# A change to a kernel

A Trainium2 kernel in raw Bass. Each change is traced through the code before it is run; then its result is given, and at the end why.

## The inputs

From the reference program:

~~~python
kernel_name = 'mk_lm_tower_d1_tok_ids256_r4_1c4cf9'
~~~

The reference program's inputs, by name, type and shape:

~~~text
x: int32 [8, 256]
L0_tok_byte_embed: float32 [64, 32]
L0_tok_channel_embed: float32 [4, 32]
L0_tok_start_token: float32 [32]
L0_tok_in_w: float32 [64, 32]
L0_tok_in_b: float32 [64]
L0_tok_conv_w: float32 [6, 64, 64, 3]
L0_tok_conv_b: float32 [6, 64]
L0_tok_pw_w: float32 [6, 64, 64]
L0_tok_pw_b: float32 [6, 64]
L0_tok_out1_w: float32 [64, 64]
L0_tok_out1_b: float32 [64]
L0_tok_out2_w: float32 [64, 64]
L0_tok_out2_b: float32 [64]
L0_attn_Q: float32 [8, 64, 64]
L0_attn_E: float32 [8, 64, 64]
L0_ffn_ln1_w: float32 [64]
L0_ffn_ln2_w: float32 [64]
L0_ffn_wq: float32 [64, 64]
L0_ffn_wk: float32 [32, 64]
L0_ffn_wv: float32 [32, 64]
L0_ffn_wo: float32 [64, 64]
L0_ffn_router_w: float32 [8, 64]
L0_ffn_w1: float32 [8, 170, 64]
L0_ffn_w2: float32 [8, 64, 170]
L0_ffn_w3: float32 [8, 170, 64]
~~~

## The kernel

This version passes the check below. Parts that the changes do not touch are left out, as marked.

~~~python
import concourse.bass as bass
from concourse import mybir
from contextlib import ExitStack
import numpy as np
B, T, C, V, EMB = 8, 256, 64, 64, 32
LAYERS, TAPS, PAD = 6, 3, 64
HEADS = 8
NH, NKV, HD = 4, 2, 16
NE, HID, MAIN = 8, 170, 128
REM = HID - MAIN
PAIRS, TILES, P = 4, 16, 128
CH = NE + NE // 2
NEG = -1e30
ATT_SCALE, FFN_SCALE, HH_SCALE = 64.0, 16.0, 4.0
def tower(nc, x, tcn_w, tcn_b, out2_b, emb, in_b, attn_q, attn_e, qkv_w, wo_t, ln1, ln2, router,
# ... lines 16 to 22 left out
    with ctx:
# ... lines 24 to 34 left out
        qkT = early[0:96, 0:TILES * 6 * P // 2].bitcast(bf16).rearrange("p (g n t) -> p g n t", n=6, t=P)
# ... lines 36 to 54 left out
        L = sb("L", [P, TILES, V])
        h = sb("h", [P, TILES, V])
# ... lines 57 to 59 left out
        stat = sb("stat", [P, 16, TILES])
# ... lines 61 to 65 left out
        sTs = sb("sTs", [P, TILES, P], f16)
# ... lines 67 to 79 left out
        xf = sb("xf", [P, TILES, C])
        hx = sb("hx", [P, TILES, C])
# ... lines 82 to 88 left out
        hTs = sb("hTs", [P, TILES, P], f16)
        rope = sb("rope", [P, 4, 96])
        rot = sb("rot", [P, 4, 96])
        qst = sb("qst", [P, 2, 4, 6, 6, HD], bf16)
        vaug = sb("vaug", [P, TILES, NKV, 32])
        nmx = sb("nmx", [P, TILES, NH])
# ... lines 95 to 98 left out
        rec = sb("rec", [P, TILES, NH])
# ... lines 100 to 105 left out
        rw = sb("rw", [P, NE])
        rwh = sb("rwh", [P, 2, NE], f16)
        w1s = sb("w1s", [P, CH, P])
        w1h = sb("w1h", [P, 2, CH, P], f16)
        w3h = sb("w3h", [P, 2, CH, P], f16)
        w2h = sb("w2h", [P, 2, NE, C], f16)
        w2xh = sb("w2xh", [P, 2, NE // 2, P], f16)
        w2in = hTs[:, :, :].rearrange("p a b -> p (a b)").bitcast(f32)
        w2s = w2in[:, 0:NE * C].rearrange("p (e c) -> p e c", c=C)
        w2x = w2in[:, NE * C:2 * NE * C].rearrange("p (k c) -> p k c", c=P)
        x2 = idx[:, :, :].rearrange("p a b -> p (a b)").bitcast(f32).rearrange("p (g c) -> p g c", c=C)
        fTs = onehot[:, :, :].rearrange("p a b -> p (a b)").bitcast(f16).rearrange("p (g c) -> p g c", c=P)
        lg = sb("lg", [P, 4, 4, NE])
        ge = sqr[:, 0, :, :].rearrange("p a (i j) -> p a i j", j=NE)
        gt = sqr[:, 1, :, :].rearrange("p a (i j) -> p a i j", j=NE)
        lowidx = sb("lowidx", [P, NE, NE])
        gate = sb("gate", [P, TILES, NE])
        sil = qT[:, :, 3, :]
        moe = qst[:, :, :, :, :, :].rearrange("p a b c d e -> p (a b c d e)")[:, 0:4 * 2 * NE * C].bitcast(f32) \
            .rearrange("p (a e c) -> p a e c", a=4, e=NE)
        fin = L
        names = ["ld_tok", "ld_emb", "ld_tcn0", "ld_tcn1", "ld_attn", "ld_ffn", "ld_w1", "ld_w3", "ld_w2", "stored",
                 "gchain", "consts", "memz", "bd_zero", "vchain", "embc_ready", "table_ps", "table_ready",
                 "onehot_ready", "emb_ps", "x_ready", "conv_ps", "hid_ready", "out_gelu", "pw_ps", "pw_gelu", "out1_ps",
                 "logits_ps", "logits_read", "lsub_ready", "exp_ready", "lsum_ready", "ln_ready", "var_ready", "rstd_ready",
# ... lines 131 to 137 stand in the diff
                 "mix_ready", "fin_ready", "wts_ready", "w1cast", "w2_scaled", "w2_cast", "hx_ready", "hi_ready", "lo_ready", "wt_zero_low", "wt_zero_high"]
        S = {n: sem(n) for n in names}
        QKV_BANK = (5, 5, 2, 0)
        STACK_B = {(0, 0): 6, (0, 1): 7, (1, 1): 8, (1, 2): 9, (2, 1): 10, (2, 2): 11, (4, 1): 12, (4, 2): 13,
                   (5, 0): 14, (5, 1): 15}
        GATE_STEPS = ((6, 7, 8), (12, 13, 14), (36, 37, 38), (39, 46, 47))
        def stack_bank(g):
            return g % 2 if g < 6 else 1
        block = ctx.enter_context(nc.Block())
        def xrows(half):
            return x[4 * half:4 * half + 4, 0:T - 1]
        @block.sync
        def _(sp):
            sp.dma_start(embp[0:EMB, :], emb[:, :]).then_inc(S["ld_emb"], 16)
            sp.dma_start(embp[EMB:EMB + 1, V:2 * V], in_b[:, :]).then_inc(S["ld_emb"], 16)
            for half in range(2):
                sp.dma_start(idx[64 * half:64 * half + 64, :, 1:T],
                             xrows(half).unsqueeze(0).to_broadcast([64, 4, T - 1])).then_inc(S["ld_tok"], 16)
            tw = tcn_w.rearrange("c (n o) -> c n o", o=C)
            for lo, hi, s in ((0, TAPS + 1, "ld_tcn0"), (TAPS + 1, NBLK, "ld_tcn1")):
                for half in range(2):
                    q = slice(64 * half, 64 * half + 64)
                    sp.dma_start(Wt[q, lo:hi, q], tw[:, lo:hi, :]).then_inc(S[s], 16)
                if lo == 0:
                    for half in range(2):
                        sp.dma_start(bt[64 * half:64 * half + 64, :], tcn_b[:, :]).then_inc(S[s], 16)
            sp.dma_start(b2bc[:, :], out2_b[:, :].to_broadcast([P, V])).then_inc(S["ld_tcn1"], 16)
            for half in range(2):
                q = slice(64 * half, 64 * half + 64)
                sp.dma_start(qw[q, :, :], attn_q.rearrange("c (a m) -> c a m", m=P)).then_inc(S["ld_attn"], 16)
            sp.dma_start(ew[:, :, :], attn_e.rearrange("(a two) j i -> (two j) a i", two=2)).then_inc(S["ld_attn"], 16)
            for half in range(2):
                q = slice(64 * half, 64 * half + 64)
# ... lines 171 to 179 left out
            for n_ in range(NH):
                sp.dma_start(wo_sb[32 * n_:32 * n_ + HD, C * n_:C * n_ + C],
                             wo_t[HD * n_:HD * n_ + HD, :]).then_inc(S["ld_ffn"], 16)
# ... lines 183 to 187 left out
            for n, (wm, wr, s) in enumerate(((w1m, w1r, "ld_w1"), (w3m, w3r, "ld_w3"))):
                if n:
                    sp.wait_ge(S["w1cast"], 1)
                for half in range(2):
                    q = slice(64 * half, 64 * half + 64)
# ... lines 193 to 196 left out
            for g in range(TILES):
# ... lines 198 to 200 left out
            sp.wait_ge(S["stored"], 16 * TILES)
        @block.gpsimd
        def _(pool):
            n = [0]
            def link(ins):
                n[0] += 1
                ins.then_inc(S["gchain"], 1)
                pool.wait_ge(S["gchain"], n[0])
            made = [0]
            def const(ins):
                made[0] += 1
                ins.then_inc(S["consts"], 1)
# ... lines 213 to 223 left out
            nc.gpsimd.affine_select(out=wo_sb[:, NH * C:NWO], in_=wo_sb[:, NH * C:NWO],
                                    compare_op=ALU.not_equal, fill=1.0, base=-HD, pattern=[[-32, NH]],
# ... lines 226 to 233 left out
            for half in range(2):
                q = slice(64 * half, 64 * half + 64)
# ... lines 236 to 255 left out
            def split(dst, src, ready):
                link(nc.gpsimd.tensor_copy(dst[:, :, 0, :], src))
                nc.gpsimd.tensor_tensor(dst[:, :, 1, :], src, dst[:, :, 0, :], ALU.subtract).then_inc(S[ready], 1)
            def inverse_root(dst, src, p, before, ready):
                g4 = slice(4 * p, 4 * p + 4)
                pool.wait_ge(S[before], p + 1)
                nc.gpsimd.tensor_tensor(stat[:, dst, g4], stat[:, src, g4], neghalf[:, 0:4], ALU.pow) \
# ... lines 263 to 270 left out
            def first_h(p):
                g4 = slice(4 * p, 4 * p + 4)
                pool.wait_ge(S["ln_ready"], 1)
                nc.gpsimd.tensor_tensor(h[:, g4, :], L[:, g4, :], stat[:, 1, g4].unsqueeze(2)
                                        .to_broadcast([P, 4, V]), ALU.subtract).then_inc(S["h_ready"], 1)
# ... lines 276 to 291 left out
            def head_sum(b):
                pool.wait_ge(S["ym_ready"], 2 * b + 2)
                m = ym[:, b % 2, :, :, :]
                link(nc.gpsimd.tensor_tensor(m[:, :, 0:2, :], m[:, :, 0:2, :], m[:, :, 2:4, :], ALU.add))
                link(nc.gpsimd.tensor_tensor(m[:, :, 0, :], m[:, :, 0, :], m[:, :, 1, :], ALU.add))
                nc.gpsimd.tensor_tensor(x2[:, 2 * b:2 * b + 2, :], m[:, :, 0, :], xf[:, 2 * b:2 * b + 2, :],
                                        ALU.add).then_inc(S["x2_ready"], 1)
                pool.wait_ge(S["x2_ready"], b + 1)
            def both_rows(p):
                g4 = slice(4 * p, 4 * p + 4)
                nc.gpsimd.tensor_tensor(hx[:, g4, :], h[:, g4, :], x2[:, g4, :], ALU.add).then_inc(S["hx_ready"], 1)
                pool.wait_ge(S["hx_ready"], p + 1)
            def low_part(u):
                v, i = u // 3, u % 3
                pool.wait_ge(S["hi_ready"], u + 1)
                if v >= 3:
                    pool.wait_ge(S["w2_ps"], 4 * (v - 2))
                nc.gpsimd.tensor_tensor(hhx[:, v % 3, 1, i, :], hh[:, u % RING, :], hhx[:, v % 3, 0, i, :],
                                        ALU.subtract).then_inc(S["lo_ready"], 1)
                pool.wait_ge(S["lo_ready"], u + 1)
            pool.wait_ge(S["w2_scaled"], 2)
            for i, (dst, src) in enumerate(((w2h, w2s), (w2xh, w2x))):
                link(nc.gpsimd.tensor_copy(dst[:, 0, :, :], src))
                nc.gpsimd.tensor_tensor(dst[:, 1, :, :], src, dst[:, 0, :, :], ALU.subtract).then_inc(S["w2_cast"], 1)
                pool.wait_ge(S["w2_cast"], i + 1)
# ... lines 317 to 322 stand in the diff
                                        ALU.subtract).then_inc(S["o_low"], 1)
                pool.wait_ge(S["o_low"], g + 1)
            for g in range(TILES):
                p, s = g // 4, g % 4
                if g:
# ... lines 328 to 334 stand in the diff
                if s == 2 and p:
                    square2_root(p - 1)
                if s == 3:
                    if p:
                        second_split(p - 1)
# ... lines 340 to 345 stand in the diff
                    square2_root(3)
                if b == 2:
                    second_split(3)
                if b in (5, 6, 8):
                    third_split((b - 4) // 2 if b > 5 else 0)
                if b in (3, 5, 7):
                    third_root((b - 3) // 2)
                head_sum(b - 1)
                if b % 2 == 0:
                    both_rows(b // 2 - 1)
            for u in range(PAIRS * CH):
                low_part(u)
                if u == 2:
                    third_root(PAIRS - 1)
                if u == 6:
                    third_split(PAIRS - 1)
        @block.scalar
        def _(act):
            def conv_gelu(l, p):
                act.wait_ge(S["conv_ps"], PAIRS * l + p + 1)
                if l:
                    act.wait_ge(S["pw_ps"], PAIRS * (l - 1) + p + 1)
                nc.scalar.activation(hid1[:, p, :], bank[p][:, 0:T], ACT.Gelu,
                                     bias=bt[:, l:l + 1]).then_inc(S["hid_ready"], 1)
            def pw_gelu(l, p):
# ... lines 371 to 404 left out
            def chunk_rows(p):
                act.wait_ge(S["s_ready"], p + 1)
                act.wait_ge(S["consts"], 9)
                for src in range(2):
                    for dst in range(2):
                        sq = slice(64 * src, 64 * src + 64)
                        dq = slice(64 * dst, 64 * dst + 64)
                        o = bdS[dq, 8 * p:8 * p + 8, dq].rearrange("p (a cc) i -> p a cc i", cc=2)[:, :, src, :]
                        r = nc.scalar.copy(o, s2[sq, p % 2, :, dst, :])
                r.then_inc(S["bdS_ready"], 1)
            def turned_rows(p):
                act.wait_ge(S["tr32_ps"], p + 1)
                for hf in range(2):
                    q = slice(64 * hf, 64 * hf + 64)
# ... lines 419 to 423 left out
            def outer_out(p):
                act.wait_ge(S["M_ps"], p + 1)
                for hf in range(2):
                    q = slice(64 * hf, 64 * hf + 64)
# ... lines 428 to 438 left out
                    act.wait_ge(S["o_low"], g - 1)
                nc.scalar.mul(oT[:, g % 2, :, :].rearrange("p a (cc t) -> p cc a t", cc=2),
                              bank[6][:, :].rearrange("p (cc a t) -> p cc a t", cc=2, a=4), 1.0 / ATT_SCALE) \
                    .then_inc(S["o_ready"], 1)
                act.wait_ge(S["o_ready"], g + 1)
                if g >= 2:
                    act.wait_ge(S["e_ps"], g - 1)
                nc.scalar.copy(oTx[:, g % 2, 0, :, :], oT[:, g % 2, :, :]).then_inc(S["o_high"], 1)
            def h_rows(p):
                act.wait_ge(S["trh_ps"], p + 1)
                nc.scalar.copy(hTs[:, 4 * p:4 * p + 4, :].rearrange("p a b -> p (a b)"),
                               bank[QKV_BANK[p]][:, 0:256].bitcast(f16)).then_inc(S["hTs_ready"], 1)
            def stacked(g):
                act.wait_ge(S["stk_ps"], g + 1)
                nc.scalar.copy(qkT[:, g, :, :].rearrange("p a b -> p (a b)"),
                               bank[stack_bank(g)][0:96, 0:384].bitcast(bf16)).then_inc(S["stk_ready"], 1)
            chunk_rows(0)
            turned_rows(0)
            outer_out(0)
            for a in range(4):
                q_out(0, a)
            exponentials(0)
            exponentials(1)
            for g in range(TILES):
                p, s = g // 4, g % 4
# ... lines 464 to 473 stand in the diff
                    chunk_rows(p + 1)
                if s == 0 and p >= 2:
                    h_rows(p - 2)
                if s == 1 and p + 1 < PAIRS:
                    turned_rows(p + 1)
                if s == 2 and p + 1 < PAIRS:
                    outer_out(p + 1)
                    for a in range(3):
                        q_out(p + 1, a)
                if p == PAIRS - 1:
                    stacked(s)
            def probs(b, u):
                act.wait_ge(S["p2_ps"], 3 * b + u + 1)
                if b >= 2:
                    act.wait_ge(S["y_ps"], b - 1)
                nc.scalar.activation(pT[:, b % 2, u, :], bank[5 + (3 * b + u) % 2][:, :],
                                     ACT.Exp).then_inc(S["exp2_ready"], 1)
            def y_rows(b):
                act.wait_ge(S["y_ps"], b + 1)
                if b >= 2:
                    act.wait_ge(S["wo_ps"], 2 * b - 2)
                nc.scalar.copy(yT[:, b % 2, :], bank[7][:, 0:T]).then_inc(S["yT_ready"], 1)
            def f_rows(p, b_):
                act.wait_ge(S["trf_ps"], p + 1)
                nc.scalar.copy(fTs[:, 4 * p:4 * p + 4, :].rearrange("p a b -> p (a b)"),
# ... lines 499 to 549 left out
        def _(dve):
            n = [0]
            def link(ins):
                n[0] += 1
                ins.then_inc(S["vchain"], 1)
                dve.wait_ge(S["vchain"], n[0])
# ... lines 556 to 561 left out
            for d in range(2):
                link(V_.tensor_scalar(embc[0:EMB, d, :], embp[0:EMB, 0:V], embp[0:EMB, 2 * V:2 * V + 1], None,
                                      ALU.add))
                link(V_.tensor_copy(inw2[:, d, :], embp[:, V:2 * V]))
            V_.tensor_tensor(startc[0:EMB, :], embp[0:EMB, 2 * V + 1:2 * V + 2], embp[0:EMB, 2 * V:2 * V + 1],
                             ALU.add).then_inc(S["embc_ready"], 1)
# ... lines 568 to 580 left out
            def residual(l, p):
                dve.wait_ge(S["pw_gelu"], PAIRS * l + p + 1)
                dve.wait_ge(S["conv_ps"], PAIRS * l + p + 1)
                V_.tensor_tensor(Xp[:, p, PAD:PAD + T], Xp[:, p, PAD:PAD + T], hid2[:, p, :], ALU.add) \
                    .then_inc(S["x_ready"], 1)
            def split16(hi, lo, src, scale, scratch):
                link(V_.tensor_scalar(scratch, src, scale, None, ALU.mult))
                link(V_.tensor_copy(hi, scratch))
                link(V_.tensor_tensor(lo, scratch, hi, ALU.subtract))
            def weights_setup(stage):
                if stage == 0:
# ... lines 592 to 595 left out
                    V_.tensor_tensor(ewx[:, 1, :, :], ew[:, :, :], ewx[:, 0, :, :], ALU.subtract) \
# ... lines 597 to 604 left out
                elif stage in (2, 3):
                    dve.wait_ge(S["ld_w1" if stage == 2 else "ld_w3"], 64)
                    dst = w1h if stage == 2 else w3h
                    link(V_.tensor_scalar(w1s[:, :, :], w1s[:, :, :], lns[:, 1:2], FFN_SCALE, ALU.mult, ALU.mult))
                    link(V_.tensor_copy(dst[:, 0, :, :], w1s[:, :, :]))
                    V_.tensor_tensor(dst[:, 1, :, :], w1s[:, :, :], dst[:, 0, :, :], ALU.subtract) \
# ... lines 611 to 622 left out
            def logits_out(p):
                g4 = slice(4 * p, 4 * p + 4)
                dve.wait_ge(S["logits_ps"], p + 1)
                (V_.tensor_tensor(L[:, g4, :].rearrange("p (hf tt) v -> p tt hf v", hf=2),
                                      bank[4 + p][:, 0:256].rearrange("p (tt hf v) -> p tt hf v", tt=2, hf=2),
                                      b2bc[:, :].unsqueeze(1).unsqueeze(1).to_broadcast([P, 2, 2, V]), ALU.add)
                 .then_inc(S["logits_read"], 1))
            def ln0_a(p):
                g4 = slice(4 * p, 4 * p + 4)
                dve.wait_ge(S["logits_read"], p + 1)
                link(V_.tensor_reduce(stat[:, 2, g4], L[:, g4, :], AX, ALU.max))
                V_.tensor_tensor(L[:, g4, :], L[:, g4, :], bc4(stat[:, 2, g4]), ALU.subtract) \
                    .then_inc(S["lsub_ready"], 1)
                dve.wait_ge(S["lsub_ready"], p + 1)
            def centre(p, src, c_, q_, at, ready):
                g4 = slice(4 * p, 4 * p + 4)
                link(V_.tensor_reduce(stat[:, 2, g4], src, AX, ALU.add))
                link(V_.scalar_tensor_tensor(c_, bc4(stat[:, 2, g4]), -1.0 / V, src, ALU.mult, ALU.add))
                link(V_.tensor_tensor(q_, c_, c_, ALU.mult))
                link(V_.tensor_reduce(stat[:, 9, g4], q_, AX, ALU.add))
                V_.tensor_scalar(stat[:, at, g4], stat[:, 9, g4], 1.0 / V, 1e-5, ALU.mult, ALU.add) \
# ... lines 644 to 646 left out
            def exp_sum(p):
                dve.wait_ge(S["exp_ready"], p + 1)
                V_.tensor_reduce(stat[:, 0, 4 * p:4 * p + 4], ex[:, p % 2, :, :], AX, ALU.add) \
                    .then_inc(S["lsum_ready"], 1)
            def ln0_c(p):
                g4 = slice(4 * p, 4 * p + 4)
# ... lines 653 to 668 left out
            def ln2_a(p):
                g4 = slice(4 * p, 4 * p + 4)
                dve.wait_ge(S["e_ps"], 4 * p + 4)
                dve.wait_ge(S["h_ready"], p + 1)
                V_.tensor_tensor(h[:, g4, :], h[:, g4, :], bank[7][:, 0:256].rearrange("p (a c) -> p a c", a=4),
                                 ALU.add).then_inc(S["h2_ready"], 1)
                dve.wait_ge(S["h2_ready"], p + 1)
            def ln2_b(p):
                if p:
                    dve.wait_ge(S["hr_ready"], p)
                centre(p, h[:, 4 * p:4 * p + 4, :], cenB[:, :, :], sqrB[:, :, :], 11, "var2_ready")
            def ln2_c(p):
                g4 = slice(4 * p, 4 * p + 4)
                dve.wait_ge(S["rstd2_ready"], p + 1)
                link(V_.tensor_tensor(xf[:, g4, :], cenB[:, :, :], bc4(stat[:, 12, g4]), ALU.mult))
                link(V_.tensor_tensor(stat[:, 10, g4], stat[:, 12, g4], stat[:, 12, g4], ALU.mult))
                link(V_.tensor_tensor(stat[:, 10, g4], stat[:, 10, g4], stat[:, 9, g4], ALU.mult))
                V_.tensor_scalar(stat[:, 5, g4], stat[:, 10, g4], 1.0 / V, 1e-6, ALU.mult, ALU.add) \
                    .then_inc(S["q1_ready"], 1)
            def ln2_d(p):
                g4 = slice(4 * p, 4 * p + 4)
                dve.wait_ge(S["rinv_ready"], p + 1)
                if p:
                    dve.wait_ge(S["hsplit_ready"], p)
                V_.tensor_tensor(hrB[:, :, :], xf[:, g4, :], bc4(stat[:, 6, g4]), ALU.mult) \
# ... lines 694 to 699 stand in the diff
                for d in range(2):
                    def half(ap, k):
                        return ap.rearrange("p a (n two e) -> p a n two e", two=2, e=8)[:, :, :, k, :]
                    link(V_.tensor_tensor(half(rot[:, :, :], d), half(qk, 1 - d), half(sin4[:, :, :], d), ALU.mult))
                dve.wait_ge(S["consts"], 13)
# ... lines 705 to 711 stand in the diff
                r6 = rope[:, :, :].rearrange("p a (n e) -> p a n e", e=HD)
                t6 = rot[:, :, :].rearrange("p a (n e) -> p a n e", e=HD)
                d_ = qst[:, p % 2, :, :, :, :]
                link(V_.tensor_copy(d_[:, :, :, 0, :], r6))
                link(V_.tensor_tensor(t6, r6, d_[:, :, :, 0, :], ALU.subtract))
                link(V_.tensor_copy(d_[:, :, 0:4, 3, :], t6[:, :, 0:4, :]))
                link(V_.tensor_copy(d_[:, :, 4:6, 1, :], t6[:, :, 4:6, :]))
                V_.tensor_tensor(d_[:, :, 0:4, 5, :], t6[:, :, 0:4, :], d_[:, :, 0:4, 3, :], ALU.subtract)
                V_.tensor_tensor(d_[:, :, 4:6, 2, :], t6[:, :, 4:6, :], d_[:, :, 4:6, 1, :], ALU.subtract)
                V_.tensor_copy(d_[:, :, 0:4, 1, :], d_[:, :, 0:4, 0, :])
                V_.tensor_copy(d_[:, :, 0:4, 2, :], d_[:, :, 0:4, 0, :])
# ... lines 723 to 730 stand in the diff
            residual(LAYERS - 1, 2)
            logits_out(0)
            ln0_a(0)
            residual(LAYERS - 1, 3)
            ln0_b(0)
            logits_out(1)
            ln0_c(0)
            logits_out(2)
            logits_out(3)
            ln0_a(1)
            ln0_b(1)
            ln0_a(2)
            ln0_a(3)
            dve.wait_ge(S["consts"], 6)
            for g in range(TILES):
                p, s = g // 4, g % 4
                mask_omega(g)
# ... lines 748 to 754 stand in the diff
                    ln0_c(p + 1)
                if s == 1 and p:
                    ln2_a(p - 1)
                    ln2_b(p - 1)
                if s == 2:
                    if p:
                        ln2_c(p - 1)
                    if p >= 2:
                        rotary(p - 2)
                if s == 3:
                    if p:
                        ln2_d(p - 1)
                    if p + 2 < PAIRS:
                        ln0_b(p + 2)
                    if p >= 2:
                        exact_parts(p - 2)
            def row_max(b):
                for u in range(3):
                    dve.wait_ge(S["p1_ps"], 3 * b + u + 1)
                    g, h0, nh = (2 * b, 0, 4) if u == 0 else (2 * b + 1, 2 * (u - 1), 2)
                    V_.tensor_reduce(nmx[:, g, h0:h0 + nh],
                                     bank[3 + (3 * b + u) % 2][:, :].rearrange("p (n s) -> p n s", n=nh),
                                     AX, ALU.max, negate=True).then_inc(S["max_ready"], 1)
                dve.wait_ge(S["max_ready"], 3 * b + 3)
                src, d_, r_ = nmx[:, 2 * b:2 * b + 2, :], nms[:, b % 2, :, :, :], nmr[:, b % 2, :, :]
                if b >= 2:
                    dve.wait_ge(S["nmT_ps"], b - 1)
                link(V_.tensor_copy(d_[:, :, :, 0], src))
                link(V_.tensor_tensor(r_, src, d_[:, :, :, 0], ALU.subtract))
                link(V_.tensor_copy(d_[:, :, :, 1], r_))
                V_.tensor_tensor(d_[:, :, :, 2], r_, d_[:, :, :, 1], ALU.subtract).then_inc(S["nms_ready"], 1)
# ... lines 786 to 800 left out
            def rms_square(p):
                g4 = slice(4 * p, 4 * p + 4)
                dve.wait_ge(S["x2_ready"], 2 * p + 2)
                link(V_.tensor_tensor(sqr[:, p % 2, :, :], x2[:, g4, :], x2[:, g4, :], ALU.mult))
                link(V_.tensor_reduce(stat[:, 10, g4], sqr[:, p % 2, :, :], AX, ALU.add))
                V_.tensor_scalar(stat[:, 7, g4], stat[:, 10, g4], 1.0 / C, 1e-6, ALU.mult, ALU.add) \
                    .then_inc(S["ss_ready"], 1)
            def rms_rows(p):
                g4 = slice(4 * p, 4 * p + 4)
# ... lines 810 to 816 left out
            def router_in(p):
                g4 = slice(4 * p, 4 * p + 4)
# ... lines 819 to 822 left out
                link(V_.tensor_tensor(l_, ps, b8(stat[:, 10, g4]), ALU.subtract))
# ... lines 824 to 828 left out
                e_j = l_.unsqueeze(2).to_broadcast([P, 4, NE, NE])
                low = lowidx[:, :, :].unsqueeze(1).to_broadcast([P, 4, NE, NE])
                link(V_.tensor_tensor(gt[:, :, :, :], e_j, e_i, ALU.is_gt))
                link(V_.tensor_tensor(ge[:, :, :, :], e_j, e_i, ALU.is_ge))
                link(V_.tensor_tensor(ge[:, :, :, :], ge[:, :, :, :], low, ALU.mult))
            def ranks_end(p):
                g4 = slice(4 * p, 4 * p + 4)
                link(V_.tensor_tensor(ge[:, :, :, :], ge[:, :, :, :], gt[:, :, :, :], ALU.max))
                link(V_.tensor_reduce(gate[:, g4, :], ge[:, :, :, :], AX, ALU.add))
            def gates(p):
                g4 = slice(4 * p, 4 * p + 4)
                l_ = lg[:, p, :, :]
                link(V_.scalar_tensor_tensor(gate[:, g4, :], gate[:, g4, :], 1.5, l_, ALU.is_lt, ALU.mult))
                link(V_.tensor_reduce(stat[:, 10, g4], l_, AX, ALU.add))
                link(V_.tensor_reduce(stat[:, 9, g4], gate[:, g4, :], AX, ALU.add))
                link(V_.scalar_tensor_tensor(stat[:, 9, g4], stat[:, 10, g4], 1e-9, stat[:, 9, g4], ALU.mult, ALU.add))
                link(V_.reciprocal(stat[:, 10, g4], stat[:, 9, g4]))
                V_.scalar_tensor_tensor(gate[:, g4, :], gate[:, g4, :], 1.0 / (HH_SCALE * FFN_SCALE),
                                        b8(stat[:, 10, g4]), ALU.mult, ALU.mult) \
                    .then_inc(S["gate_ready"], 1)
                dve.wait_ge(S["gate_ready"], p + 1)
            row_max(0)
            rotary(2)
            max_out(0)
            for b in range(B + 1):
# ... lines 854 to 860 stand in the diff
                if b == 2:
                    ln2_d(3)
                if b == 3:
                    rotary(3)
                if b == 4:
                    exact_parts(3)
                if b in (5, 6, 8):
                    rms_rows((b - 4) // 2 if b > 5 else 0)
                if b in (7, 8):
                    router_in(b - 7)
                if b >= 1:
                    share(2 * b - 2)
                if b + 1 < B:
                    max_out(b + 1)
                if b == 1:
                    ln2_c(3)
                if b in (3, 5, 7):
                    rms_square((b - 3) // 2)
                if b >= 1:
                    share(2 * b - 1)
            def mix(g):
                dve.wait_ge(S["w2_ps"], 16 * (g // 4) + 12 + g % 4 + 1)
                V_.tensor_tensor(moe[:, g % 4, :, :], bank[4 + g % 4][:, :].rearrange("p (e c) -> p e c", e=NE),
                                 gate[:, g, :].unsqueeze(2).to_broadcast([P, NE, C]), ALU.mult) \
                    .then_inc(S["mix_ready"], 1)
            def reduce_rows(g):
                dve.wait_ge(S["mix_ready"], g + 1)
                dve.wait_ge(S["hx_ready"], PAIRS)
                link(V_.tensor_reduce(fin[:, g, :], moe[:, g % 4, :, :].rearrange("p e c -> p c e"), AX, ALU.add))
                V_.tensor_tensor(fin[:, g, :], fin[:, g, :], hx[:, g, :], ALU.add).then_inc(S["fin_ready"], 1)
            for n_ in range(PAIRS):
                for k in range(NE // 2):
                    for i in range(3):
# ... lines 894 to 912 left out
                        for p_, (first, second, third) in enumerate(GATE_STEPS):
# ... lines 914 to 919 left out
            for g in range(TILES - 4, TILES):
# ... lines 921 to 923 left out
        def _(pe):
# ... lines 925 to 1003 left out
            def outer_sums(p):
                pe.wait_ge(S["sTs_ready"], p + 1)
                for hf in range(2):
                    for k in range(3):
                        o = bank[1][:, 64 * (3 * hf + k):64 * (3 * hf + k) + 64]
                        parts = [(2 * hf, 64 if k == 0 else P)] + ([(2 * hf + 1, 64)] if k == 2 else [])
                        for i, (a, rows) in enumerate(parts):
                            r = mm(o, s2[0:rows, p % 2, a, :, :].rearrange("p a b -> p (a b)"),
                                   s2[0:rows, p % 2, a, 0, :], i == 0, i == len(parts) - 1)
# ... lines 1013 to 1054 left out
            def project(g):
                pe.wait_ge(S["o_low"], g + 1)
                if g == 0:
                    pe.wait_ge(S["logits_read"], 4)
                if g % 4 == 0 and g:
                    pe.wait_ge(S["h2_ready"], g // 4)
                for a in range(4):
                    for n, (x_, w_) in enumerate(((0, 0), (0, 1), (1, 0))):
                        r = mm(bank[7][:, 64 * (g % 4):64 * (g % 4) + 64], oTx[:, g % 2, x_, a, :], ewx[:, w_, a, :],
                               a == 0 and n == 0, a == 3 and n == 2)
                r.then_inc(S["e_ps"], 1)
            def rows(p):
                pe.wait_ge(S["hsplit_ready"], p + 1)
                before = (("logits_read", 2), ("v_ready", 1), ("q_ready", TILES), ("nmT_ready", 4))[p]
                pe.wait_ge(S[before[0]], before[1])
                b_ = bank[QKV_BANK[p]]
                for a in range(4):
                    r = nc.tensor.transpose(b_[:, 64 * a:64 * a + 64].bitcast(f16),
                                            shlB[:, a, :, :].rearrange("p a b -> p (a b)"), ident16[:, :])
                r.then_inc(S["trh_ps"], 1)
            def qkv(p):
                pe.wait_ge(S["hTs_ready"], p + 1)
                if p == 0:
                    pe.wait_ge(S["w1cast"], 1)
                for a in range(4):
                    for w in range(2):
                        r = mm(bank[QKV_BANK[p]][:, P * a:P * a + P], hTs[:, 4 * p + a, :], qkvh[:, w, :], w == 0, w == 1)
# ... lines 1082 to 1088 stand in the diff
                    pe.wait_ge(S["stk_ready"], g - 1 if g < 6 else g)
                for n_ in range(6):
                    r = nc.tensor.transpose(bank[stack_bank(g)][0:96, 64 * n_:64 * n_ + 64].bitcast(bf16),
                                            qst[:, p % 2, g % 4, n_, :, :].rearrange("p a b -> p (a b)"),
                                            identb[:, :])
                r.then_inc(S["stk_ps"], 1)
            def scores_for_max(b, u):
                pe.wait_ge(S["stk_ready"], 2 * b + (1 if u == 0 else 2))
                U = 3 * b + u
                if U == 0:
                    pe.wait_ge(S["consts"], 14)
                    pe.wait_ge(S["q_ready"], TILES)
                if U == 1:
                    pe.wait_ge(S["om_ready"], TILES)
                if U >= 2:
                    pe.wait_ge(S["max_ready"], U - 1)
                o = bank[3 + U % 2]
                if u == 0:
                    mm(o[:, :], identb[:, :], mask_t[:, :, :].rearrange("p a b -> p (a b)"), True, False)
                    for n_ in range(NH):
                        r = mm(o[:, P * n_:P * n_ + P], qkT[:, 2 * b, n_, :], qkT[:, 2 * b, NH + n_ // 2, :],
                               False, n_ == NH - 1)
                else:
                    for i in range(2):
                        n_ = 2 * (u - 1) + i
                        mm(o[:, T * i:T * i + T].rearrange("p (a s) -> p a s", a=2),
                           qkT[:, 2 * b + 1, n_, :], qkT[:, 2 * b:2 * b + 2, NH + n_ // 2, :], True, False)
                        r = mm(o[:, T * i + P:T * i + T], identb[:, :], mask_t[:, 0, :], False, True)
                r.then_inc(S["p1_ps"], 1)
            def max_rows(b):
# ... lines 1119 to 1121 left out
                if b == 0:
                    pe.wait_ge(S["stk_ready"], 5)
                if b == 4:
                    pe.wait_ge(S["v_ready"], PAIRS)
# ... lines 1126 to 1129 left out
            def scores_shifted(b, u):
                pe.wait_ge(S["nmT_ready"], b + 1)
                U = 3 * b + u
                if U == 0:
                    pe.wait_ge(S["v_ready"], 2)
                if U == 1:
                    pe.wait_ge(S["o_ready"], TILES)
# ... lines 1137 to 1154 left out
            def values(b):
                pe.wait_ge(S["exp2_ready"], 3 * b + 3)
                pe.wait_ge(S["v_ready"], b // 2 + 1)
# ... lines 1158 to 1168 left out
            def out_rows(b, a):
# ... lines 1170 to 1173 left out
                else:
                    pe.wait_ge(S["v_ready"], 3)
# ... lines 1176 to 1178 left out
            def f_transposed(p, b_):
                pe.wait_ge(S["fsplit_ready"], p + 1)
                if p == 0:
                    pe.wait_ge(S["stk_ready"], TILES)
                elif p == 1:
                    pe.wait_ge(S["rexp_in"], 1)
                elif p == 2:
                    pe.wait_ge(S["exp2_ready"], 3 * B)
                else:
                    pe.wait_ge(S["mix_ready"], 1)
                for a in range(4):
                    r = nc.tensor.transpose(bank[b_][:, 64 * a:64 * a + 64].bitcast(f16),
                                            shl[:, p % 2, a, :, :].rearrange("p a b -> p (a b)"), ident16[:, :])
                r.then_inc(S["trf_ps"], 1)
            def routed(p, b_):
                pe.wait_ge(S["fTs_ready"], p + 1)
                if p == 2:
                    pe.wait_ge(S["yT_ready"], B)
                if p == 3:
                    pe.wait_ge(S["mix_ready"], 5)
                for a in range(4):
                    for w in range(2):
                        r = mm(bank[b_][:, NE * a:NE * a + NE], fTs[:, 4 * p + a, :], rwh[:, w, :], w == 0, w == 1)
                r.then_inc(S["rt_ps"], 1)
            prep(0)
            outer_sums(0)
            for a in range(4):
                query(0, a)
            omega(0)
# ... lines 1208 to 1213 stand in the diff
                    omega(g + 1)
                else:
                    if g + 1 < TILES:
                        omega(g + 1)
                    attend(g)
                if s == 2 and p + 1 < PAIRS:
                    outer_sums(p + 1)
                    query(p + 1, 0)
                if g:
                    project(g - 1)
                if s == 1 and p + 1 < PAIRS:
                    prep(p + 1)
# ... lines 1226 to 1245 stand in the diff
                    stack(STACK_B[b, place])
            for b in range(B + 1):
                if b + 1 < B:
                    scores_for_max(b + 1, 0)
                    scores_for_max(b + 1, 1)
                if b >= 1:
                    values(b - 1)
                if b + 1 < B:
                    scores_for_max(b + 1, 2)
                stack_at(b, 0)
                if b == 3:
                    qkv(3)
                if b in (6, 7):
                    f_transposed(b - 6, 1)
                if b < B:
                    scores_shifted(b, 0)
                if b >= 1:
                    out_rows(b - 1, 0)
                if b < B:
                    scores_shifted(b, 1)
                if b in (6, 7):
                    routed(b - 6, 1)
                if b + 1 < B:
                    max_rows(b + 1)
# ... lines 1270 to 1275 left out
                if b == 2:
                    rows(3)
            def down(n_, k, t_):
# ... lines 1279 to 1289 left out
                c = slice(P * t_, P * t_ + P)
                parts = ((0, 0), (0, 1), (1, 0))
                for n, (x_, w_) in enumerate(parts):
                    mm(o[:, P * k:P * k + P], hhx[:, v % 3, x_, 2, c], w2xh[:, w_, k, :], n == 0, False)
                for i in range(2):
                    e = 2 * k + i
                    for n, (x_, w_) in enumerate(parts):
# ... lines 1297 to 1299 left out
            for n_ in range(PAIRS):
                rhs = fTs[:, 4 * n_:4 * n_ + 4, :].rearrange("p a b -> p (a b)")
                pe.wait_ge(S["fTs_ready"], n_ + 1)
                for k in range(NE // 2):
                    for i in range(3):
# ... lines 1305 to 1307 left out
                        for w_, b0, read, done in ((w1h, 0, "sil_ready", "a_ps"), (w3h, 2, "hh_ready", "b_ps")):
                            if u == 0:
                                pe.wait_ge(S["nmT_ready" if b0 == 0 else "ym_ready"], B if b0 == 0 else TILES)
                                pe.wait_ge(S["w1cast"], 2)
                            if u == 1:
                                pe.wait_ge(S["rexp_in" if b0 == 0 else "max_ready"], 2 if b0 == 0 else 3 * B)
# ... lines 1314 to 1332 left out
def kernel(**inputs):
# ... lines 1334 to 1347 left out
    inv = 1.0 / 10000.0 ** (_np.arange(0, HD, 2, dtype=_np.float32) / HD)
    ang = _np.outer(_np.arange(T, dtype=_np.float32), inv)
    ang = _np.concatenate([ang, ang], axis=-1)
    sign = _np.repeat(_np.array([-1.0, 1.0], _np.float32), HD // 2)
    scale = _np.repeat(_np.array([0.25] * NH + [1.0] * NKV, _np.float32), HD)[None] / FFN_SCALE
# ... lines 1353 to 1377 left out
~~~

## The check

Each version is built for the chip and then run in the instruction-level simulator with its race detector on. The run must end, and the outputs must be finite and agree with the reference within bounds. A version can fail by a data race, a semaphore race, a deadlock, NaN or inf, wrong values, a read of memory that it has not written, or a refusal by the build. The simulator fills memory that was never written with NaN and refuses most reads of bytes that still belong to an earlier tile. The race detector takes semaphore waits and drains, with what follows from them, as order. Queue order serves between TensorE's matmuls and transposes, except in the row-tile case below; on another engine it does not order a compute instruction's write after an earlier compute instruction's read, whatever the distance. It also counts as data races, when nothing orders them, two engines on one PSUM bank and 32-partition quadrant, reads included; two matmuls from different row tiles of one tiling mode into one bank and quadrant; and two Pool instructions in which different Q7 cores both read or both write the same 16 partitions, the cores being counted from each operand's start partition. A wait on an engine's compute instruction covers its earlier compute instructions. Most reads of SBUF or PSUM bytes last written under another tensor's name are refused, padding included.

## Change 1, to the kernel above

~~~diff
--- before.py
+++ after.py
@@ -131,7 +131,7 @@
                  "s_ready", "shl_ready", "h_ready", "tr32_ps", "tr16_ps", "sTs_ready", "bdT_ready", "bdS_ready",
                  "M_ps", "M_ready", "q_ps", "q_ready", "om_ps", "om_ready", "o_ps", "o_ready", "o_high", "o_low", "e_ps", "h2_ready",
                  "var2_ready", "rstd2_ready", "q1_ready", "rinv_ready", "hr_ready", "hsplit_ready", "trh_ps", "hTs_ready",
-                 "qkv_ps", "rope_ready", "v_ready", "split_ready", "stk_ps", "stk_ready", "p1_ps", "max_ready",
+                 "qkv_ps", "rope_ready", "parts2_ready", "v_ready", "split_ready", "stk_ps", "stk_ready", "p1_ps", "max_ready",
                  "nms_ready", "nmT_ps", "nmT_ready", "p2_ps", "exp2_ready", "y_ps", "y_ready", "yT_ps", "yT_ready",
                  "wo_ps", "x2_ready", "ym_ready", "ss_ready", "r2_ready", "fs_ready", "fsplit_ready", "trf_ps", "fTs_ready",
                  "rt_ps", "rexp_in", "rexp_ready", "gate_ready", "a_ps", "b_ps", "sil_ready", "hh_ready", "w2_ps",
@@ -317,6 +317,24 @@
             variance_root(0)
             first_split(0)
             variance_root(1)
+            def pair_parts(p):
+                pool.wait_ge(S["rope_ready"], 1)
+                pool.wait_ge(S["stk_ps"], 4 * (p - 1))
+                r6 = rope[:, :, :].rearrange("p a (n e) -> p a n e", e=HD)
+                t6 = rot[:, :, :].rearrange("p a (n e) -> p a n e", e=HD)
+                d_ = qst[:, p % 2, :, :, :, :]
+                q_, k_ = slice(0, 4), slice(4, 6)
+                link(nc.gpsimd.tensor_copy(d_[:, :, :, 0, :], r6))
+                link(nc.gpsimd.tensor_tensor(t6, r6, d_[:, :, :, 0, :], ALU.subtract))
+                link(nc.gpsimd.tensor_copy(d_[:, :, q_, 3, :], t6[:, :, q_, :]))
+                link(nc.gpsimd.tensor_copy(d_[:, :, k_, 1, :], t6[:, :, k_, :]))
+                link(nc.gpsimd.tensor_tensor(d_[:, :, q_, 5, :], t6[:, :, q_, :], d_[:, :, q_, 3, :], ALU.subtract))
+                link(nc.gpsimd.tensor_tensor(d_[:, :, k_, 2, :], t6[:, :, k_, :], d_[:, :, k_, 1, :], ALU.subtract))
+                for i, (heads, dst, src) in enumerate(((q_, 1, 0), (q_, 2, 0), (q_, 4, 3), (k_, 3, 0), (k_, 5, 0),
+                                                       (k_, 4, 1))):
+                    nc.gpsimd.tensor_copy(d_[:, :, heads, dst, :], d_[:, :, heads, src, :]) \
+                        .then_inc(S["parts2_ready"], 1)
+                    pool.wait_ge(S["parts2_ready"], i + 1)
             def low_rows(g):
                 pool.wait_ge(S["o_high"], g + 1)
                 nc.gpsimd.tensor_tensor(oTx[:, g % 2, 1, :, :], oT[:, g % 2, :, :], oTx[:, g % 2, 0, :, :],
@@ -328,7 +346,9 @@
                     low_rows(g - 1)
                 if s == 0 and p + 1 < PAIRS:
                     first_split(p + 1)
-                if s == 1:
+                if g == 4:
+                    first_h(0)
+                if s == 1 and p:
                     first_h(p)
                     if p:
                         variance2_root(p - 1)
@@ -340,6 +360,7 @@
                     if p + 2 < PAIRS:
                         variance_root(p + 2)
             low_rows(TILES - 1)
+            pair_parts(2)
             for b in range(1, B + 1):
                 if b == 1:
                     variance2_root(3)
@@ -464,10 +485,10 @@
                 if s == 3 and p + 1 < PAIRS:
                     q_out(p + 1, 3)
                 o_out(g)
-                if g == 0:
+                if g == 2:
                     exponentials(2)
                     exponentials(3)
-                if g == 1:
+                if g == 3:
                     act.wait_ge(S["lsum_ready"], PAIRS)
                     nc.scalar.activation(stat[:, 1, :], stat[:, 0, :], ACT.Ln).then_inc(S["ln_ready"], 1)
                 if s == 0 and p + 1 < PAIRS:
@@ -694,6 +715,8 @@
                     .then_inc(S["hr_ready"], 1)
             def rotary(p):
                 dve.wait_ge(S["qkv_ps"], p + 1)
+                if p == 3:
+                    dve.wait_ge(S["parts2_ready"], 6)
                 src = bank[QKV_BANK[p]][:, :].rearrange("p (a c) -> p a c", a=4)
                 qk = src[:, :, 0:96]
                 link(V_.tensor_tensor(rope[:, :, :], qk, cos4[:, :, :], ALU.mult))
@@ -705,7 +728,11 @@
                 V_.tensor_scalar(vaug[:, 4 * p:4 * p + 4, :, 0:HD],
                                  src[:, :, 96:128].rearrange("p a (n e) -> p a n e", e=HD), 1.0 / FFN_SCALE, None,
                                  ALU.mult).then_inc(S["v_ready"], 1)
-                link(V_.tensor_tensor(rope[:, :, :], rope[:, :, :], rot[:, :, :], ALU.add))
+                ins = V_.tensor_tensor(rope[:, :, :], rope[:, :, :], rot[:, :, :], ALU.add)
+                if p == 2:
+                    ins.then_inc(S["rope_ready"], 1)
+                else:
+                    link(ins)
             def exact_parts(p):
                 if p >= 2:
                     dve.wait_ge(S["stk_ps"], 4 * (p - 1))
@@ -723,8 +750,9 @@
                 V_.tensor_copy(d_[:, :, 0:4, 4, :], d_[:, :, 0:4, 3, :])
                 V_.tensor_copy(d_[:, :, 4:6, 3, :], d_[:, :, 4:6, 0, :])
                 V_.tensor_copy(d_[:, :, 4:6, 5, :], d_[:, :, 4:6, 0, :])
+                n_split = min(p, 2) + 1
                 V_.tensor_copy(d_[:, :, 4:6, 4, :], d_[:, :, 4:6, 1, :]).then_inc(S["split_ready"], 1)
-                dve.wait_ge(S["split_ready"], p + 1)
+                dve.wait_ge(S["split_ready"], n_split)
             dve.wait_ge(S["ld_tcn1"], 48)
             residual(LAYERS - 1, 0)
             residual(LAYERS - 1, 1)
@@ -748,7 +776,7 @@
                 if g == 0:
                     exp_sum(0)
                     exp_sum(1)
-                if g == 1:
+                if g == 3:
                     exp_sum(2)
                     exp_sum(3)
                 if s == 0 and p + 1 < PAIRS:
@@ -854,7 +882,6 @@
                 if b + 1 < B:
                     row_max(b + 1)
                 if b == 0:
-                    exact_parts(2)
                     ln2_a(3)
                 if b == 1:
                     ln2_b(3)
@@ -1082,7 +1109,10 @@
                 r.then_inc(S["qkv_ps"], 1)
             def stack(g):
                 p = g // 4
-                pe.wait_ge(S["split_ready"], p + 1)
+                if p == 2:
+                    pe.wait_ge(S["parts2_ready"], 6)
+                else:
+                    pe.wait_ge(S["split_ready"], min(p, 2) + 1)
                 if g < 2:
                     pe.wait_ge(S[("bdT_ready", "M_ready")[g]], PAIRS)
                 else:
@@ -1208,6 +1238,8 @@
             pe.wait_ge(S["ld_attn"], 48)
             for g in range(TILES):
                 p, s = g // 4, g % 4
+                if s == 0 and p >= 2:
+                    rows(p - 2)
                 if s == 3 and p + 1 < PAIRS:
                     query(p + 1, 3)
                     attend(g)
@@ -1226,20 +1258,18 @@
                 if s == 2 and p + 1 < PAIRS:
                     query(p + 1, 1)
                     query(p + 1, 2)
-                if s == 0 and p >= 2:
-                    rows(p - 2)
                 if s == 1 and p >= 2:
                     qkv(p - 2)
                 if p == PAIRS - 1:
                     stack(s)
+            scores_for_max(0, 0)
+            rows(2)
+            scores_for_max(0, 1)
+            qkv(2)
             project(TILES - 1)
-            scores_for_max(0, 0)
-            scores_for_max(0, 1)
-            rows(2)
             stack(4)
             scores_for_max(0, 2)
             stack(5)
-            qkv(2)
             max_rows(0)
             def stack_at(b, place):
                 if (b, place) in STACK_B:
~~~

### Trace

1. The hunks in order.
- Names: a new semaphore `parts2_ready`. `rope_ready` is already in the list.
- Pool: new `pair_parts(p)` reads `rope`, writes `rot` and `qst[:, p % 2]`, waits `rope_ready` and `stk_ps`, and increments `parts2_ready` six times.
- Pool loop: `first_h(0)` moves from g=1 to g=4. `pair_parts(2)` follows `low_rows(15)`.
- Act: `exponentials(2)`, `exponentials(3)` move to g=2 and the Ln moves to g=3.
- DVE `rotary`: p=3 waits `parts2_ready` 6. For p=2 the last add increments `rope_ready` in place of a link.
- DVE `exact_parts`: the wait becomes `min(p, 2) + 1`. `exp_sum(2)`, `exp_sum(3)` move to g=3. `exact_parts(2)` is removed.
- PE `stack`: p=2 waits `parts2_ready` 6; the others wait `split_ready` `min(p, 2) + 1`.
- PE order: `rows(p - 2)` moves to the head of g=8 and g=12. The tail becomes scores(0,0), rows(2), scores(0,1), qkv(2), project(15), stack(4), scores(0,2), stack(5).

2. Does `pair_parts` compute what `exact_parts` did? Old q slots: 0 = high, 3 = second, 5 = third, 1 and 2 copy 0, 4 copies 3. Old k slots: 0 = high, 1 = second, 2 = third, 3 and 5 copy 0, 4 copies 1. The new list is `(q_, 1, 0), (q_, 2, 0), (q_, 4, 3), (k_, 3, 0), (k_, 5, 0), (k_, 4, 1)` after the six linked instructions. All 12 slots are filled with the same values. Each of the first six is linked, so a core never reads an unfinished predecessor.

3. Are the operands legal for Pool? `rope`, `rot` and `qst` are SBUF, never PSUM. Each is 128 partitions from partition 0, so core k keeps its own 16 partitions. Access patterns are partition, 4, heads, 16, which is four dimensions. The mixed fp32 minus 16-bit subtraction has the form of `split`, and the ALU type is fp32. Nothing here asks for a refusal.

4. Can Pool read `rope` too early, or write `rot` under a DVE read? DVE `rotary(2)` ends with the add that reads `rope` and `rot` and writes `rope`, carrying `rope_ready`. Pool waits for 1. That wait covers this add and DVE's earlier work, including `exact_parts(1)`, the previous user of both buffers. Only p=2 increments the semaphore, so the value 1 has one source.

5. Can DVE overwrite them while Pool works? The next writer is `rotary(3)` at b=3, and it waits `parts2_ready` 6 before its first multiply. The sixth increment follows all Pool reads and writes. The missing link at the p=2 add is also covered, because reaching 6 follows from `rope_ready` 1. `max_out(0)` stands next on DVE, and its printed relatives touch `nms`, `nmr` and `nmx`, not `rope`.

6. Is `qst[:, 0]` free? p=2 gives slot 0, last read by stack(0..3). Pool waits `stk_ps` 4*(2-1)=4, which is stack(3), and PE had waited `split_ready` 1 before them. So both the read and `exact_parts(0)`'s writes precede. PE reads the new data in stack(8..11), each waiting `parts2_ready` 6. `exact_parts(3)` writes slot 1 after `stk_ps` 8, that is after stack(4..7).

7. Do the `split_ready` counts fit? The calls are p=0, 1, 3, giving 1, 2, 3. DVE waits 1, 2 and min(3,2)+1=3. stack(0..3) wait 1, stack(4..7) wait 2, stack(12..15) wait 3. No wait exceeds the total of three. `moe`, which lies over `qst`, is written by DVE long after DVE itself observed `parts2_ready` 6 and PE's products.

8. Does Pool's new block close a cycle? It needs `rotary(2)`, which needs `qkv_ps` 3 and sits after `row_max(0)`, which needs `p1_ps` 3. scores(0,2) follows qkv(2), project(15) and stack(4) on PE. Project(15) needs `o_low` 16, from `low_rows(15)`, which Pool issues before `pair_parts(2)`. stack(4) needs `split_ready` 2 from DVE g=15. None of these needs later Pool work. What Pool delays is `variance2_root(3)`, wanted by `ln2_c(3)` in DVE b=1, and `rotary(2)` precedes that.

9. The moved exponentials. Act g=2 produces `exp_ready` 3 and 4 after `o_out(2)`. DVE g=3 first does `mask_omega(3)`, served by omega(3) from PE g=2, then `exp_sum(2)` and `exp_sum(3)`. Act g=3 issues `q_out(1,3)` and `o_out(3)`, then waits `lsum_ready` 4. `o_out(3)` needs attend(3), which follows mask 3. No backward edge appears. `lsub_ready` for all p is reached before the DVE loop. The body of `exponentials` is left out; its slot reuse has `exp_sum(0)` and `exp_sum(1)` at DVE g=0 to serve it.

10. `first_h(0)` at Pool g=4 waits `ln_ready` 1, set by Act g=3. Its reader is `ln2_a(0)` at DVE g=5, waiting `h_ready` 1. At g=5 Pool runs `first_h(1)`, so order and counts stay 1, 2, 3, 4. In the hunk `if s == 1 and p`, g=1 now does nothing, and its inner `if p` work was absent there before as well. No printed reader of `h` comes earlier.

11. `rows(0)` at the head of PE g=8 waits `hsplit_ready` 1. Pool g=7 gives it after `low_rows(6)`, whose Act `o_out(6)` needs o_ps 7 and e_ps 5, both from PE g≤6. The norm chain is: e_ps 4 at PE g=4, `ln2_a(0)` and `ln2_b(0)` at DVE g=5, the roots at Pool g=5 and 6, `ln2_d(0)` at DVE g=7. DVE g=7 needs omega(7) from PE g=6. So PE's wait is met by work issued before g=8.

12. `rows(1)` at g=12 likewise: e_ps 8 is project(7) at PE g=8, `ln2_d(1)` is DVE g=11, whose mask needs omega(11) from PE g=10. It also waits `v_ready` 1, from `rotary(0)` at DVE g=10, which needs qkv(0) of PE g=9. That needs Act `h_rows(0)` at g=8. All precede g=12. Bank 5 is guarded by `logits_read` 2 and then `v_ready` 1, the increment on the last read of the bank.

13. The tail. scores(0,0) waits `stk_ready` 1 and uses bank 3; rows(2) waits `hsplit_ready` 3 and `q_ready` 16 for bank 2; scores(0,1) waits `om_ready` 16 for bank 4. `hsplit_ready` 3 comes from Pool g=15 after `ln2_d(2)`, which rests on e_ps 12, not on project(15). project(15) uses bank 7, and no printed access enters it between. `ln2_a(3)` still waits e_ps 16. Groups in banks 2, 3, 4 and 7 each finish before another starts in their bank, so no `has_written` bits are lost, as the Trainium skill's PSUM page describes them.

14. One new dependency matters: qkv(2) waits `hTs_ready` 3 and now stands before stack(4). If Act issued `stacked(4)` before `h_rows(2)`, PE and Act would wait on each other. Those Act tail lines are left out. The old PE order was rows(2), then stack(4); an Act stream following it copies `h_rows(2)` first. The printed lines show no cycle, but this point is not closed by one.

15. Weighing. The riskiest new accesses are Pool's writes of `rot` and `qst[:, 0]`. They are closed by `pool.wait_ge(S["rope_ready"], 1)` and the `stk_ps` wait before, and by the two `parts2_ready` 6 waits after. Counts agree, the values match, and the reordered waits reach earlier work only. The remaining doubt is the unseen Act tail order of step 14, which would be a deadlock. The forecast is a pass.

Verdict before the run: it passes the check (chance of passing: 84 in 100).

### Result

The version passed the check.

## Why change 1 passed

A near version deadlocked:

~~~text
DeadlockException: Deadlock detected!
simulate(): machine quiescent with 60 timeline(s) still parked — deadlock:
  core 0 I-1814: parked on SemWait { wait: SyncWait { sync_type: semaphore, id: 170, ant_name: Some("p1_ps"), wait_mode: sem_ge_imm, wait_value: Some(3), wait_reg: None }, receive_overhead_ns: 7 }
  core 0 I-313: parked on SemWait { wait: SyncWait { sync_type: semaphore, id: 164, ant_name: Some("rope_ready"), wait_mode: sem_ge_imm, wait_value: Some(1), wait_reg: None }, receive_overhead_ns: 8 }
[cut]
~~~

From that version to this one:

~~~diff
--- before.py
+++ after.py
@@ -1264,4 +1264,5 @@
                     stack(s)
             scores_for_max(0, 0)
+            rows(2)
             scores_for_max(0, 1)
             qkv(2)
~~~

The change moves `qkv(2)` ahead of `scores_for_max(0, 2)` on TensorE, and that is where it could most easily have broken. `qkv(2)` first executes `pe.wait_ge(S["hTs_ready"], p + 1)`, so it needs 3. That increment comes from Act's `h_rows(2)`, which waits `trh_ps` 3, and `rows(2)` supplies it. The line `rows(2)`, issued before `qkv(2)`, keeps the chain fed.

The near version lacks that line. Its message fits. `p1_ps` parked at 3 is likely DVE's `row_max(0)`: the two earlier scores give 2, and the third sits behind the blocked `qkv(2)`. `rope_ready` parked at 1 is likely Pool in `pair_parts(2)`, whose producer `rotary(2)` follows `row_max(0)` on DVE. The cut message does not name the parked TensorE wait, so that link comes from the code.

With `rows(2)` present, `rotary(2)` runs and increments `rope_ready`. Pool then writes `rot` and `qst[:, 0]` after `stk_ps` 4, and both `stack(8..11)` and `rotary(3)` wait `parts2_ready` 6. The deciding rule is from the code: where the chain that feeds a wait starts in the same in-order stream, that stream must issue the call that starts the chain before the wait itself.

On a chip. No chip run of this version is shown, and a pass in the simulator leaves that open.

The trace in hindsight. The forecast was right. Steps 4 to 8 close the Pool handoff, and step 14 found the spot that mattered: "qkv(2) waits `hTs_ready` 3 and now stands before stack(4)". Step 14 left the Act tail open, because those lines are left out, and asked only about Act's order. It did not state that `rows(2)` ahead of `qkv(2)` feeds `trh_ps` 3, though step 13 had traced what `rows(2)` itself waits for. The passing run settles the doubt: no cycle arises between `h_rows(2)` and `stacked(4)`. Step 9 also rested on the left-out body of `exponentials`, where the run shows no fault.

To carry over. When a reorder moves a waiting TensorE call such as `qkv(2)` forward, follow its semaphore through the other engine back to the TensorE call that starts the chain, and check that this call is still issued first.
